# A change to a kernel

A Trainium2 kernel in raw Bass. Each change is traced through the code before it is run; then its result is given, and at the end why.

## The inputs

The reference program's inputs, by name, type and shape:

~~~text
L0_attn_x: float32 [4, 1024, 128]
L0_attn_Wq: float32 [128, 128]
L0_attn_bq: float32 [128]
L0_attn_Wk: float32 [128, 128]
L0_attn_bk: float32 [128]
L0_attn_Wv: float32 [128, 128]
L0_attn_bv: float32 [128]
L0_attn_Wo: float32 [128, 128]
L0_attn_bo: float32 [128]
L0_attn_beta: float32 [16]
L0_attn_t: float32 [16]
L0_attn_ln_w: float32 [128]
L0_attn_ln_b: float32 [128]
L0_ffn_gate_w: float32 [128, 8]
L0_ffn_gate_b: float32 [8]
L0_ffn_expert_w: float32 [8, 128, 128]
L0_ffn_expert_b: float32 [8, 128]
L1_attn_wq: float32 [128, 64]
L1_attn_bq: float32 [64]
L1_attn_wk: float32 [128, 64]
L1_attn_bk: float32 [64]
L1_attn_wv: float32 [128, 64]
L1_attn_bv: float32 [64]
L1_attn_wo: float32 [64, 128]
L1_attn_bo: float32 [128]
L1_ffn_Wq: float32 [128, 128]
L1_ffn_routers: float32 [255, 128]
L1_ffn_leaf_keys: float32 [256, 128]
L1_ffn_leaf_values: float32 [256, 128]
L1_ffn_Wout_w: float32 [128, 128]
L1_ffn_Wout_b: float32 [128]
~~~

## The kernel

This version passes the check below. Parts that the changes do not touch are left out, as marked.

~~~python
from contextlib import ExitStack
import concourse.bass as bass
from concourse import mybir
F32 = mybir.dt.float32
BF16 = mybir.dt.bfloat16
I32 = mybir.dt.int32
ALU = mybir.AluOpType
ACT = mybir.ActivationFunctionType
AX = mybir.AxisListType
P = 128
B, N, D = 4, 1024, 128
TB = N // P
NT = B * TB
H, DH = 16, 8
NH = B * H
HALF = 512
EPS = 1e-5
SIGN_OFF = 0x7FFFFFFF
E = 8
THRESHOLD = 0.1
DA = 64
DEPTH = 8
LEAVES = 2 ** DEPTH
NODES = LEAVES - 1
MASKED = -100000000000.0
PARTS = 3
TERMS = PARTS * PARTS * DH
MROW = 96
SIGMA_ROWS = 96
SLOTS = 3
TAU_RING = 8
MAG_RING = 3
VEC_COLS = 224
CHUNK = 2
SIG_RING = 8
CHUNK_LAG = 3
PV_LAG = 7
MAX_UNITS = [[0, 1], [2], [3], [4, 5], [6], [7], [], []]
MT_STEP, FT_STEP = 6, 7
COLS = DH + 1
PAIRS = [(kind, half) for kind in range(2) for half in range(2)]
def build(nc, a, out):
    with ExitStack() as ctx:
        def sb(name, shape, dt=F32):
            return ctx.enter_context(nc.sbuf_tensor(name, shape, dt))
        def dram(name, shape, dt):
            return nc.dram_tensor(name, shape, dt, kind="Internal").ap()
        w = {}
        w["ident"] = sb("ident", [P, P])
# ... lines 50 to 55 left out
        w["shape"] = sb("kernel_shape", [P, NH, 2])
# ... lines 57 to 76 left out
        for engine in ("dve", "pool", "sp", "pe"):
            w[f"{engine}_passed"] = ctx.enter_context(nc.semaphore(f"{engine}_passed"))
# ... lines 79 to 84 left out
def alone(eng, passed):
    eng.sem_inc(passed, 1)
def load_weights(nc, a, w):
    with ExitStack() as ctx:
        raw = ctx.enter_context(nc.sbuf_tensor("raw_w", [P, 4, D], F32))
        tree = ctx.enter_context(nc.sbuf_tensor("raw_tree", [P, 6, D], F32))
        tree_t = ctx.enter_context(nc.sbuf_tensor("tree_t", [P, 5, D], F32))
        turned_tree = ctx.enter_context(nc.psum_tensor("turned_tree", [P, 2, 4, D], F32))
        made = ctx.enter_context(nc.psum_tensor("made", [P, 2, 512], F32))
        tree_ready = ctx.enter_context(nc.semaphore("tree_ready"))
        made_ready = ctx.enter_context(nc.semaphore("made_ready"))
        loaded2 = ctx.enter_context(nc.semaphore("loaded2"))
        bt = ctx.enter_context(nc.sbuf_tensor("beta_t", [P, 4, H], F32))
        turned = ctx.enter_context(nc.psum_tensor("turned_w", [P, 4, D], F32))
        loaded = ctx.enter_context(nc.semaphore("loaded"))
        ident_ready = ctx.enter_context(nc.semaphore("ident_ready"))
        turned_ready = ctx.enter_context(nc.semaphore("turned_ready"))
        shape_step = ctx.enter_context(nc.semaphore("shape_step"))
        const_ready = ctx.enter_context(nc.semaphore("const_ready"))
# ... lines 104 to 183 left out
                dve.tensor_scalar(w["shape"][:, b * H:(b + 1) * H, 0], bt[:, 0, :], 2.0, None, ALU.mult)
                dve.tensor_tensor(w["shape"][:, b * H:(b + 1) * H, 1], bt[:, 2, :], bt[:, 3, :], ALU.add)
# ... lines 186 to 195 left out
def project_heads(nc, a, w):
    with ExitStack() as ctx:
        def sb(name, shape, dt=F32):
            return ctx.enter_context(nc.sbuf_tensor(name, shape, dt))
        def sem(name):
            return ctx.enter_context(nc.semaphore(name))
# ... lines 202 to 210 left out
        pt = ctx.enter_context(nc.psum_tensor("ps_turn", [P, 2, HALF], F32))
        pq = ctx.enter_context(nc.psum_tensor("ps_qk", [P, 2, 2, HALF], F32))
        pv = ctx.enter_context(nc.psum_tensor("ps_v", [P, 2, HALF], F32))
# ... lines 214 to 304 left out
        def _(pool):
            with pool.Fori(0, B) as b:
                pool.wait_ge(h_ready, b * TB + TB)
                xs = w["x"][:, bass.ds(b * TB, TB), :].rearrange("p t d -> p (t d)")
                pool.tensor_tensor(xs, xs, h[:, :, :].rearrange("p t d -> p (t d)"), ALU.add).then_inc(x_done, 1)
        @block.sync
        def _(sp):
            with sp.Fori(0, B) as b:
                for s, scratch in enumerate((w["q_parts"], w["k_parts"])):
                    sp.wait_ge(split_step, b * 10 + 5 * (s + 1))
                    for i in range(PARTS):
                        sp.dma_start(scratch[bass.ds(b * H, H), i], parts[:, s, i, :]).then_inc(stored, 16)
            sp.wait_ge(stored, 16 * n_stores * B)
def attend_heads(nc, a, w):
    with ExitStack() as ctx:
        def sb(name, shape, dt=F32):
            return ctx.enter_context(nc.sbuf_tensor(name, shape, dt))
        def ps(name, shape, dt=F32):
            return ctx.enter_context(nc.psum_tensor(name, shape, dt))
        def sem(name):
            return ctx.enter_context(nc.semaphore(name))
        qop = sb("q_operand", [P, SLOTS, N], BF16)
        kop = sb("k_operand", [P, SLOTS, N], BF16)
        vop = sb("v_operand", [P, SLOTS, TB, COLS])
        shape = sb("shape_operand", [P, SLOTS, 2])
        tau = sb("tau_weights", [P, TAU_RING, N])
        mag = sb("magnitudes", [P, MAG_RING, N])
        grown = sb("grown", [P, N - VEC_COLS])
        sig = sb("sigma_weights", [P, SIG_RING, N])
        halfmax = sb("half_max", [P, TB, 2])
        rowmax = sb("row_max", [P, TB])
        mrow = sb("max_rows", [TB, 2, P], BF16)
        sums = sb("sums", [P, HALF])
        rden = sb("rden", [P, 4, 4])
        scaled = sb("scaled", [P, 4, 4, DH])
        ps_tau = ps("ps_tau", [P, 2, 2, HALF])
        ps_sig = ps("ps_sig", [P, 2, HALF])
        ps_misc = ps("ps_misc", [P, HALF])
        ps_acc = ps("ps_acc", [P, HALF])
        idle_rows_ready = sem("idle_rows_ready")
        ops_loaded = [sem(f"ops_loaded{slot}") for slot in range(SLOTS)]
        head_copied = sem("head_copied")
        tau_ready, tau_done = sem("tau_scores_ready"), sem("tau_weights_ready")
        sig_ready, mag_ready = sem("sig_scores_ready"), sem("magnitudes_ready")
        grown_ready = sem("grown_ready")
        sqv_ready, sqp_ready = sem("vector_squares_ready"), sem("pool_squares_ready")
        ln_done, sig_done = sem("logs_ready"), sem("sigma_weights_ready")
        misc_ready, misc_done = sem("misc_ready"), sem("misc_read")
        max_ready, mrow_ready, mrow_loaded = sem("max_ready"), sem("mrow_ready"), sem("mrow_loaded")
        pv_done, sums_ready = sem("pv_done"), sem("sums_ready")
        norm_step = sem("norm_step")
        MAXIMA = 2 * TB + 1
        LOADED = 16 * (PARTS + 1)
        def misc_before(n, first):
            return MAXIMA if first else n * (MAXIMA + 1) + (MAXIMA - 1)
        def wait(eng, signal, value):
            if not isinstance(value, int) or value > 0:
                eng.wait_ge(signal, value)
        def heads(eng, head):
            for n in (0, 1):
                head(n, n % SLOTS, n // SLOTS, n == 0, False)
            with eng.Fori(0, (NH - 4) // SLOTS) as i:
                for k in range(2, 2 + SLOTS):
                    head(i * SLOTS + k, k % SLOTS, i + k // SLOTS, False, False)
            for n in (NH - 2, NH - 1):
                head(n, n % SLOTS, n // SLOTS, False, n == NH - 1)
        block = ctx.enter_context(nc.Block())
        @block.sync
        def _(sp):
            def load(n, slot):
                for i in range(PARTS):
                    sp.dma_start(qop[i * PARTS * DH:(i + 1) * PARTS * DH, slot, :],
                                 w["q_parts"][bass.ds(n, 1), i].to_broadcast([PARTS, DH, N]))\
                      .then_inc(ops_loaded[slot], 16)
                sp.dma_start(kop[0:TERMS, slot, :],
                             w["k_parts"][bass.ds(n, 1)].rearrange("o j d t -> (o j d) t").unsqueeze(0)
                             .to_broadcast([PARTS, PARTS * DH, N])).then_inc(ops_loaded[slot], 16)
            def rows(n, slot, misc_uses):
                sp.wait_ge(mrow_ready, n + 1)
                sp.dma_start(qop[MROW:MROW + 1, slot, :], mrow[:, 0, :]).then_inc(mrow_loaded, 16)
                sp.wait_ge(misc_done, misc_uses)
                sp.dma_start(qop[MROW + 1:MROW + 2, slot, :], mrow[:, 1, :]).then_inc(mrow_loaded, 16)
            def head(n, slot, turn, first, last):
                if isinstance(n, int) and n + 2 >= NH:
                    pass
                else:
                    wait(sp, sig_ready, n * (2 * TB))
                    alone(sp, w["sp_passed"])
                    wait(sp, tau_ready, n * TB)
                    alone(sp, w["sp_passed"])
                    load(n + 2, (slot + 2) % SLOTS)
                if not last:
                    rows(n + 1, (slot + 1) % SLOTS, misc_before(n, first) + MAXIMA)
            sp.wait_ge(idle_rows_ready, 3)
            load(0, 0)
            load(1, 1)
            rows(0, 0, MAXIMA)
            heads(sp, head)
        @block.tensor
        def _(pe):
            def score_halves(n, slot, u, before):
                for half in range(2):
                    wait(pe, misc_done, before + half)
                    pe.matmul(ps_misc[:, :], qop[0:SIGMA_ROWS, slot, u * P:(u + 1) * P],
                              kop[0:SIGMA_ROWS, slot, half * HALF:(half + 1) * HALF],
                              start=True, stop=True).then_inc(misc_ready, 1)
            def turn_maxima(n, before):
                pe.wait_ge(max_ready, n + 1)
                wait(pe, misc_done, before)
                pe.transpose(ps_misc[0:TB, 0:P], rowmax[:, :], w["ident"][:, :]).then_inc(misc_ready, 1)
            def turn_sums(n, before):
                pe.wait_ge(sums_ready, n + 1)
                wait(pe, misc_done, before)
                for t in range(4):
                    mm = pe.transpose(ps_misc[:, t * P:(t + 1) * P], sums[:, t * P:(t + 1) * P], w["ident"][:, :])
                mm.then_inc(misc_ready, 1)
            def weigh(n, slot, j, first):
                g = n * TB + j
                if j == 0:
                    wait(pe, sums_ready, n)
                    pe.wait_ge(head_copied, n * 2 + 1)
                pe.wait_ge(tau_done, g + 1)
                pe.wait_ge(sig_done, n * (TB // CHUNK) + (j // CHUNK + 1))
                for q, (kind, half) in enumerate(PAIRS):
                    at = (slot * TB + j)
                    weights = tau[:, at % TAU_RING] if kind == 0 else sig[:, at % SIG_RING]
                    mm = pe.matmul(ps_acc[32 * q:32 * q + COLS, :], vop[:, slot, j, :],
                                   weights[:, half * HALF:(half + 1) * HALF],
                                   start=(j == 0), stop=(j == TB - 1))
                mm.then_inc(pv_done, 1)
            def head(n, slot, turn, first, last):
                before = misc_before(n, first)
                used = 0
                for j in range(TB):
                    g = n * TB + j
                    keys = slice(j * P, (j + 1) * P)
                    def sigma_scores(half):
                        wait(pe, mag_ready, n * (2 * TB) + (2 * j - 1 + half))
                        pe.matmul(ps_sig[:, half, :], kop[0:SIGMA_ROWS, slot, keys],
                                  qop[0:SIGMA_ROWS, slot, half * HALF:(half + 1) * HALF],
                                  start=True, stop=True).then_inc(sig_ready, 1)
                    sigma_scores(0)
                    if j == 0:
                        pe.wait_ge(mrow_loaded, n * 32 + 32)
                    wait(pe, tau_done, n * TB + (j - 1))
                    for half in range(2):
                        mm = pe.matmul(ps_tau[:, j % 2, half, :], kop[:, slot, keys],
                                       qop[:, slot, half * HALF:(half + 1) * HALF], start=True, stop=True)
                    mm.then_inc(tau_ready, 1)
                    sigma_scores(1)
                    if not last:
                        if j == 0:
                            nxt = (slot + 1) % SLOTS
                            pe.wait_ge(ops_loaded[nxt], (turn + int(nxt == 0)) * LOADED + LOADED)
                        for u in MAX_UNITS[j]:
                            score_halves(n + 1, (slot + 1) % SLOTS, u, before + used)
                            used += 2
                        if j == MT_STEP:
                            turn_maxima(n + 1, before + used)
                            used += 1
                    if j == FT_STEP and not first:
                        turn_sums(n - 1, before + used)
                        used += 1
                    if j == TB - 1:
                        weigh(n, slot, 0, first)
                    elif not first:
                        weigh(n - 1, (slot - 1) % SLOTS, j + 1, first)
            pe.wait_ge(ops_loaded[0], LOADED)
            for u in range(TB):
                score_halves(0, 0, u, 2 * u)
            turn_maxima(0, 2 * TB)
            heads(pe, head)
            for j in range(1, TB):
                weigh(NH - 1, (NH - 1) % SLOTS, j, False)
            turn_sums(NH - 1, misc_before(NH - 1, False) + 1)
        @block.vector
        def _(dve):
            def half_maxima(u, before):
                for half in range(2):
                    dve.wait_ge(misc_ready, before + (half + 1))
                    dve.tensor_reduce(halfmax[:, u, half:half + 1], ps_misc[:, :], AX.X, ALU.max).then_inc(misc_done, 1)
            def maxima(n, before):
                dve.wait_ge(misc_done, before)
                dve.tensor_reduce(rowmax[:, :], halfmax[:, :, :], AX.X, ALU.max).then_inc(max_ready, 1)
            def split_maxima(n, before):
                dve.wait_ge(misc_ready, before + 1)
                wait(dve, mrow_loaded, n * 32)
                dve.tensor_scalar(mrow[:, 0, :], ps_misc[0:TB, 0:P], -1.0, None, ALU.mult).then_inc(mrow_ready, 1)
                dve.wait_ge(mrow_ready, n + 1)
                dve.scalar_tensor_tensor(out=mrow[:, 1, :], in0=ps_misc[0:TB, 0:P], scalar=-1.0, in1=mrow[:, 0, :],
                                         op0=ALU.mult, op1=ALU.subtract).then_inc(misc_done, 1)
            def take_sums(n):
                dve.wait_ge(pv_done, n * TB + TB)
                dve.tensor_copy(sums[:, :], ps_acc[:, :]).then_inc(sums_ready, 1)
            def normalise(n, before):
                m = ps_misc[:, :].rearrange("p (t g r) -> p t g r", t=4, g=4)
                dve.wait_ge(misc_ready, before)
                wait(dve, norm_step, n * 2)
                dve.reciprocal(rden[:, :, :], m[:, :, :, DH]).then_inc(norm_step, 1)
                dve.wait_ge(norm_step, n * 2 + 1)
                dve.tensor_tensor(scaled[:, :, :, :], m[:, :, :, 0:DH],
                                  rden[:, :, :].unsqueeze(3).to_broadcast([P, 4, 4, DH]), ALU.mult)\
                   .then_inc(misc_done, 1)
                dve.wait_ge(misc_done, before)
                s = scaled[:, :, :, :].rearrange("p t (k f) d -> p k f t d", k=2)
                dve.tensor_tensor(w["f"][:, bass.ds(n, 1), :, :].rearrange("p o (f t) d -> p (o f) t d", f=2),
                                  s[:, 0], s[:, 1], ALU.add).then_inc(norm_step, 1)
            def head(n, slot, turn, first, last):
                before = misc_before(n, first)
                used = 0
                dve.wait_ge(head_copied, n * 2 + 2)
                for j in range(TB):
                    at = slot * TB + j
                    def magnitude(half):
                        dve.wait_ge(sig_ready, n * (2 * TB) + (2 * j + half + 1))
                        if half == 0:
                            wait(dve, sqv_ready, n * TB + (j - MAG_RING + 1))
                            wait(dve, sqp_ready, n * TB + (j - MAG_RING + 1))
                        dve.tensor_scalar(mag[:, at % MAG_RING, half * HALF:(half + 1) * HALF].bitcast(I32),
                                          ps_sig[:, half, :].bitcast(I32), SIGN_OFF, None, ALU.bitwise_and)\
                           .then_inc(mag_ready, 1)
                    magnitude(0)
                    if j == 0 and not first and not (isinstance(n, int) and n == 1):
                        normalise(n - 2, before)
                    if j == FT_STEP and not first:
                        take_sums(n - 1)
                    magnitude(1)
                    if not last:
                        for u in MAX_UNITS[j]:
                            half_maxima(u, before + used)
                            used += 2
                            if u == TB - 1:
                                maxima(n + 1, before + used)
                    dve.wait_ge(mag_ready, n * (2 * TB) + (2 * j + 1))
                    wait(dve, pv_done, n * TB + (j - SIG_RING + 1))
                    u = mag[:, at % MAG_RING, 0:VEC_COLS]
                    dve.scalar_tensor_tensor(out=sig[:, at % SIG_RING, 0:VEC_COLS], in0=u, scalar=shape[:, slot, 0:1],
                                             in1=u, op0=ALU.add, op1=ALU.mult).then_inc(sqv_ready, 1)
                    if not last:
                        if j == MT_STEP:
                            split_maxima(n + 1, before + used)
                            used += 1
            dve.memset(ps_acc[:, :], 0.0)
            for u in range(TB):
                half_maxima(u, 2 * u)
            maxima(0, 2 * TB)
            split_maxima(0, 2 * TB)
            heads(dve, head)
            normalise(NH - 2, misc_before(NH - 1, False) + 1)
            take_sums(NH - 1)
            normalise(NH - 1, misc_before(NH - 1, False) + 2)
        @block.scalar
        def _(act):
            def chunk(n, slot, c):
                at = (slot * TB + c * CHUNK) % SIG_RING
                tile = sig[:, at:at + CHUNK, :]
                act.wait_ge(sqv_ready, n * TB + (c * CHUNK + CHUNK))
                act.wait_ge(sqp_ready, n * TB + (c * CHUNK + CHUNK))
                act.activation(tile, tile, ACT.Ln, bias=shape[:, slot, 1:2]).then_inc(ln_done, 1)
                act.wait_ge(ln_done, n * (TB // CHUNK) + (c + 1))
                act.activation(tile, tile, ACT.Exp, scale=-1.0).then_inc(sig_done, 1)
            def head(n, slot, turn, first, last):
                for j in range(TB):
                    at = slot * TB + j
                    act.wait_ge(tau_ready, n * TB + (j + 1))
                    wait(act, pv_done, n * TB + (j - TAU_RING + 1))
                    act.activation(tau[:, at % TAU_RING, :], ps_tau[:, j % 2, :, :].rearrange("p h q -> p (h q)"),
                                   ACT.Exp, scale=float(DH) ** -0.5).then_inc(tau_done, 1)
                    if j == 1 and not first:
                        chunk(n - 1, (slot - 1) % SLOTS, 3)
                    elif j % 2 == 1 and j > 1:
                        chunk(n, slot, (j - CHUNK_LAG) // CHUNK)
            act.preload_act_table_set("natural_log_exp_and_others")
            heads(act, head)
            chunk(NH - 1, (NH - 1) % SLOTS, 3)
        @block.gpsimd
        def _(pool):
            def copy_head(n, slot):
                pool.tensor_copy(vop[:, slot, :, :], w["v"][:, bass.ds(n, 1), :, :].rearrange("p o t c -> p (o t) c"))\
                    .then_inc(head_copied, 1)
                pool.tensor_copy(shape[:, slot, :], w["shape"][:, bass.ds(n, 1), :].rearrange("p o c -> p (o c)"))\
                    .then_inc(head_copied, 1)
            def head(n, slot, turn, first, last):
                for j in range(TB):
                    at = slot * TB + j
                    if j == 2 and not last:
                        if not first:
                            wait(pool, pv_done, (n - 1) * TB)
                        copy_head(n + 1, (slot + 1) % SLOTS)
                    pool.wait_ge(mag_ready, n * (2 * TB) + (2 * j + 2))
                    wait(pool, pv_done, n * TB + (j - SIG_RING + 1))
                    u = mag[:, at % MAG_RING, VEC_COLS:N]
                    wait(pool, sqp_ready, n * TB + j)
                    alone(pool, w["pool_passed"])
                    pool.tensor_scalar(grown[:, :], u, 1.0, shape[:, slot, 0:1], ALU.mult, ALU.add)\
                        .then_inc(grown_ready, 1)
                    pool.wait_ge(grown_ready, n * TB + (j + 1))
                    pool.tensor_tensor(sig[:, at % SIG_RING, VEC_COLS:N], u, grown[:, :], ALU.mult)\
                        .then_inc(sqp_ready, 1)
# ... lines 604 to 607 left out
            pool.wait_ge(idle_rows_ready, 3)
            copy_head(0, 0)
            heads(pool, head)
# ... lines 611 to 624 left out
def mix_experts(nc, w):
    with ExitStack() as ctx:
        def sb(name, shape, dt=F32):
            return ctx.enter_context(nc.sbuf_tensor(name, shape, dt))
        def sem(name):
            return ctx.enter_context(nc.semaphore(name))
# ... lines 631 to 648 left out
        ps_t = ctx.enter_context(nc.psum_tensor("ps_mt", [P, 2, HALF], F32))
        ps_y = ctx.enter_context(nc.psum_tensor("ps_my", [P, 2, HALF], F32))
        ps_e = ctx.enter_context(nc.psum_tensor("ps_me", [P, 2, 2, HALF], F32))
# ... lines 652 to 659 left out
        GATE = 11
# ... lines 661 to 726 left out
        def _(pool):
            with pool.Fori(0, B) as b:
                for g in range(2):
                    xs = w["x"][:, bass.ds(b * TB + 4 * g, 4), :]
                    pool.tensor_tensor(xs, xs, four(w["ln_b"]), ALU.add).then_inc(x_biased, 1)
# ... lines 732 to 799 left out
def attend_causal(nc, w):
    with ExitStack() as ctx:
        def sb(name, shape, dt=F32):
            return ctx.enter_context(nc.sbuf_tensor(name, shape, dt))
        def ps(name, shape, dt=F32):
            return ctx.enter_context(nc.psum_tensor(name, shape, dt))
        def sem(name):
            return ctx.enter_context(nc.semaphore(name))
# ... lines 808 to 846 left out
                def weigh(i):
                    dve.wait_ge(exp_ready, b * TB + (i + 1))
                    dve.reciprocal(inv[:, i:i + 1], total[:, i:i + 1]).then_inc(inv_ready, 1)
                    dve.wait_ge(inv_ready, b * TB + (i + 1))
                    dve.wait_ge(o_ready, b * TB + (i + 1))
                    dve.tensor_scalar(mixed[:, i % 2, :], ps_o[:, 0:DA], inv[:, i:i + 1], None, ALU.mult)\
                       .then_inc(mixed_ready, 1)
# ... lines 854 to 911 left out
        def _(pool):
            with pool.Fori(0, B) as b:
                pool.wait_ge(z_ready, b * TB + TB)
                for g in range(2):
                    xs = w["x"][:, bass.ds(b * TB + 4 * g, 4), :]
                    pool.tensor_tensor(xs, xs, four(w["bo1"]), ALU.add).then_inc(x_biased, 1)
# ... lines 918 to 986 left out
def descend_tree(nc, w, out):
    with ExitStack() as ctx:
        def sb(name, shape, dt=F32):
            return ctx.enter_context(nc.sbuf_tensor(name, shape, dt))
        def ps(name, shape, dt=F32):
            return ctx.enter_context(nc.psum_tensor(name, shape, dt))
        def sem(name):
            return ctx.enter_context(nc.semaphore(name))
# ... lines 995 to 1012 left out
        LEVELS = 2 * DEPTH
# ... lines 1014 to 1061 left out
        def _(pool):
            with pool.Fori(0, B) as b:
                pool.wait_ge(z_ready, b * TB + TB)
                for g in range(2):
                    xs = w["x"][:, bass.ds(b * TB + 4 * g, 4), :]
                    pool.tensor_tensor(xs, xs, four(w["bout"]), ALU.add).then_inc(x_biased, 1)
# ... lines 1068 to 1096 left out
        def _(sp):
            with sp.Fori(0, B) as b:
                sp.wait_ge(x_done, b * 2 + 2)
                sp.dma_start(out[bass.ds(b, 1)].rearrange("o (t p) d -> p (o t) d", p=P),
                             w["x"][:, bass.ds(b * TB, TB), :]).then_inc(stored, 16)
            sp.wait_ge(stored, 16 * B)
_INS = ["L0_attn_x"] + [f"L0_attn_{n}" for n in ("Wq", "bq", "Wk", "bk", "Wv", "bv", "Wo", "bo", "beta", "t", "ln_w", "ln_b")]\
# ... lines 1104 to 1106 left out
def kernel(**inputs):
# ... lines 1108 to 1112 left out
    for name in _INS:
        x = np.ascontiguousarray(inputs[name])
        arrays[f"in_{name}"] = x
        drams[name] = nc.dram_tensor(f"in_{name}", x.shape, mybir.dt.from_np(x.dtype), kind="ExternalInput").ap()
    out = nc.dram_tensor("out", (B, N, D), F32, kind="ExternalOutput").ap()
    build(nc, drams, out)
    result = run_bass_kernel_spmd(nc, [arrays], core_ids=[0])
    return result.results[0]["out"]
~~~

## The check

Each version is built for the chip and then run in the instruction-level simulator with its race detector on. The run must end, and the outputs must be finite and agree with the reference within bounds. A version can fail by a data race, a semaphore race, a deadlock, NaN or inf, wrong values, a read of memory that it has not written, or a refusal by the build. The simulator fills memory that was never written with NaN and refuses most reads of bytes that still belong to an earlier tile.

## Change 1, to the kernel above

~~~diff
--- before.py
+++ after.py
@@ -28,15 +28,17 @@
 MROW = 96
 SIGMA_ROWS = 96
 SLOTS = 3
-TAU_RING = 8
+TAU_SHIFT = 3
+TAU_RING = 6
 MAG_RING = 3
-VEC_COLS = 224
+VEC_COLS = 152
 CHUNK = 2
-SIG_RING = 8
+SIG_RING = 12
 CHUNK_LAG = 3
 PV_LAG = 7
-MAX_UNITS = [[0, 1], [2], [3], [4, 5], [6], [7], [], []]
-MT_STEP, FT_STEP = 6, 7
+MT_STEP, FT_STEP = 1, 3
+SUMS_STEP = 7
+LOOPS = (NH - 1) // SLOTS - 1
 COLS = DH + 1
 PAIRS = [(kind, half) for kind in range(2) for half in range(2)]
 def build(nc, a, out):
@@ -329,14 +331,14 @@
         shape = sb("shape_operand", [P, SLOTS, 2])
         tau = sb("tau_weights", [P, TAU_RING, N])
         mag = sb("magnitudes", [P, MAG_RING, N])
+        run = sb("running_max", [P, SLOTS, N])
         grown = sb("grown", [P, N - VEC_COLS])
         sig = sb("sigma_weights", [P, SIG_RING, N])
-        halfmax = sb("half_max", [P, TB, 2])
         rowmax = sb("row_max", [P, TB])
         mrow = sb("max_rows", [TB, 2, P], BF16)
         sums = sb("sums", [P, HALF])
         rden = sb("rden", [P, 4, 4])
-        scaled = sb("scaled", [P, 4, 4, DH])
+        quotient = sb("quotient", [P, 4, 2, DH])
         ps_tau = ps("ps_tau", [P, 2, 2, HALF])
         ps_sig = ps("ps_sig", [P, 2, HALF])
         ps_misc = ps("ps_misc", [P, HALF])
@@ -345,29 +347,38 @@
         ops_loaded = [sem(f"ops_loaded{slot}") for slot in range(SLOTS)]
         head_copied = sem("head_copied")
         tau_ready, tau_done = sem("tau_scores_ready"), sem("tau_weights_ready")
-        sig_ready, mag_ready = sem("sig_scores_ready"), sem("magnitudes_ready")
+        sig_ready, mag_ready, run_ready = sem("sig_scores_ready"), sem("magnitudes_ready"), sem("running_max_ready")
         grown_ready = sem("grown_ready")
         sqv_ready, sqp_ready = sem("vector_squares_ready"), sem("pool_squares_ready")
         ln_done, sig_done = sem("logs_ready"), sem("sigma_weights_ready")
         misc_ready, misc_done = sem("misc_ready"), sem("misc_read")
-        max_ready, mrow_ready, mrow_loaded = sem("max_ready"), sem("mrow_ready"), sem("mrow_loaded")
+        mrow_ready, mrow_loaded = sem("mrow_ready"), sem("mrow_loaded")
         pv_done, sums_ready = sem("pv_done"), sem("sums_ready")
         norm_step = sem("norm_step")
-        MAXIMA = 2 * TB + 1
         LOADED = 16 * (PARTS + 1)
-        def misc_before(n, first):
-            return MAXIMA if first else n * (MAXIMA + 1) + (MAXIMA - 1)
+        def misc_before(s):
+            return 0 if isinstance(s, int) and s <= 1 else s * 4 - 5
+        def known(value):
+            return isinstance(value, int)
         def wait(eng, signal, value):
-            if not isinstance(value, int) or value > 0:
+            if not known(value) or value > 0:
                 eng.wait_ge(signal, value)
-        def heads(eng, head):
-            for n in (0, 1):
-                head(n, n % SLOTS, n // SLOTS, n == 0, False)
-            with eng.Fori(0, (NH - 4) // SLOTS) as i:
-                for k in range(2, 2 + SLOTS):
-                    head(i * SLOTS + k, k % SLOTS, i + k // SLOTS, False, False)
-            for n in (NH - 2, NH - 1):
-                head(n, n % SLOTS, n // SLOTS, False, n == NH - 1)
+        def stages(eng, stage):
+            for s in range(SLOTS):
+                stage(s, s, 0)
+            with eng.Fori(0, LOOPS) as i:
+                for k in range(SLOTS, 2 * SLOTS):
+                    stage(i * SLOTS + k, k % SLOTS, i + k // SLOTS)
+            for s in range((LOOPS + 1) * SLOTS, NH + 2):
+                stage(s, s % SLOTS, s // SLOTS)
+        def at(s, low, high):
+            return not known(s) or low <= s <= high
+        def tau_tile(s, slot, j):
+            back = 1 if j >= TAU_SHIFT else 2
+            if not at(s, back, NH - 1 + back):
+                return None
+            tile = (j - TAU_SHIFT) % TB
+            return s - back, (slot - back) % SLOTS, tile, s * TB + (tile - back * TB)
         block = ctx.enter_context(nc.Block())
         @block.sync
         def _(sp):
@@ -380,112 +391,106 @@
                              w["k_parts"][bass.ds(n, 1)].rearrange("o j d t -> (o j d) t").unsqueeze(0)
                              .to_broadcast([PARTS, PARTS * DH, N])).then_inc(ops_loaded[slot], 16)
             def rows(n, slot, misc_uses):
-                sp.wait_ge(mrow_ready, n + 1)
+                wait(sp, mrow_ready, n + 1)
                 sp.dma_start(qop[MROW:MROW + 1, slot, :], mrow[:, 0, :]).then_inc(mrow_loaded, 16)
-                sp.wait_ge(misc_done, misc_uses)
+                wait(sp, misc_done, misc_uses)
                 sp.dma_start(qop[MROW + 1:MROW + 2, slot, :], mrow[:, 1, :]).then_inc(mrow_loaded, 16)
-            def head(n, slot, turn, first, last):
-                if isinstance(n, int) and n + 2 >= NH:
-                    pass
-                else:
-                    wait(sp, sig_ready, n * (2 * TB))
+            def stage(s, slot, turn):
+                if at(s, 1, NH):
+                    rows(s - 1, (slot - 1) % SLOTS, misc_before(s) + 3)
+                if at(s, 2, NH - 2):
+                    wait(sp, tau_ready, s * TB - TB)
                     alone(sp, w["sp_passed"])
-                    wait(sp, tau_ready, n * TB)
-                    alone(sp, w["sp_passed"])
-                    load(n + 2, (slot + 2) % SLOTS)
-                if not last:
-                    rows(n + 1, (slot + 1) % SLOTS, misc_before(n, first) + MAXIMA)
+                    load(s + 1, (slot + 1) % SLOTS)
             sp.wait_ge(idle_rows_ready, 3)
-            load(0, 0)
-            load(1, 1)
-            rows(0, 0, MAXIMA)
-            heads(sp, head)
+            for n in range(SLOTS):
+                load(n, n)
+            stages(sp, stage)
         @block.tensor
         def _(pe):
-            def score_halves(n, slot, u, before):
-                for half in range(2):
-                    wait(pe, misc_done, before + half)
-                    pe.matmul(ps_misc[:, :], qop[0:SIGMA_ROWS, slot, u * P:(u + 1) * P],
-                              kop[0:SIGMA_ROWS, slot, half * HALF:(half + 1) * HALF],
-                              start=True, stop=True).then_inc(misc_ready, 1)
-            def turn_maxima(n, before):
-                pe.wait_ge(max_ready, n + 1)
+            def turn_running(slot, half, before):
                 wait(pe, misc_done, before)
+                for t in range(4):
+                    q = half * HALF + t * P
+                    mm = pe.transpose(ps_misc[:, t * P:(t + 1) * P], run[:, slot, q:q + P], w["ident"][:, :])
+                mm.then_inc(misc_ready, 1)
+            def turn_maxima(before):
+                pe.wait_ge(misc_done, before)
                 pe.transpose(ps_misc[0:TB, 0:P], rowmax[:, :], w["ident"][:, :]).then_inc(misc_ready, 1)
-            def turn_sums(n, before):
-                pe.wait_ge(sums_ready, n + 1)
-                wait(pe, misc_done, before)
+            def turn_sums(v, before):
+                pe.wait_ge(sums_ready, v + 1)
+                pe.wait_ge(misc_done, before)
                 for t in range(4):
                     mm = pe.transpose(ps_misc[:, t * P:(t + 1) * P], sums[:, t * P:(t + 1) * P], w["ident"][:, :])
                 mm.then_inc(misc_ready, 1)
-            def weigh(n, slot, j, first):
-                g = n * TB + j
+            def weigh(v, slot, j):
                 if j == 0:
-                    wait(pe, sums_ready, n)
-                    pe.wait_ge(head_copied, n * 2 + 1)
-                pe.wait_ge(tau_done, g + 1)
-                pe.wait_ge(sig_done, n * (TB // CHUNK) + (j // CHUNK + 1))
+                    wait(pe, sums_ready, v)
+                    if at(v, 0, NH - 1):
+                        pe.wait_ge(head_copied, v * 2 + 2)
+                kinds = []
+                if at(v, 1, NH):
+                    pe.wait_ge(tau_done, v * TB + (j - TB + 1))
+                    kinds.append(0)
+                if at(v, 0, NH - 1):
+                    pe.wait_ge(sig_done, v * (TB // CHUNK) + (j // CHUNK + 1))
+                    kinds.append(1)
                 for q, (kind, half) in enumerate(PAIRS):
-                    at = (slot * TB + j)
-                    weights = tau[:, at % TAU_RING] if kind == 0 else sig[:, at % SIG_RING]
-                    mm = pe.matmul(ps_acc[32 * q:32 * q + COLS, :], vop[:, slot, j, :],
-                                   weights[:, half * HALF:(half + 1) * HALF],
-                                   start=(j == 0), stop=(j == TB - 1))
+                    if kind in kinds:
+                        tile = slot * TB + j
+                        weights = tau[:, (tile - TB) % TAU_RING] if kind == 0 else sig[:, tile % SIG_RING]
+                        mm = pe.matmul(ps_acc[32 * q:32 * q + COLS, :], vop[:, (slot - 1 + kind) % SLOTS, j, :],
+                                       weights[:, half * HALF:(half + 1) * HALF],
+                                       start=(j == 0), stop=(j == TB - 1))
                 mm.then_inc(pv_done, 1)
-            def head(n, slot, turn, first, last):
-                before = misc_before(n, first)
-                used = 0
+            def stage(s, slot, turn):
+                before = misc_before(s)
                 for j in range(TB):
-                    g = n * TB + j
                     keys = slice(j * P, (j + 1) * P)
                     def sigma_scores(half):
-                        wait(pe, mag_ready, n * (2 * TB) + (2 * j - 1 + half))
+                        wait(pe, run_ready, s * (2 * TB) + (2 * j - 1 + half))
                         pe.matmul(ps_sig[:, half, :], kop[0:SIGMA_ROWS, slot, keys],
                                   qop[0:SIGMA_ROWS, slot, half * HALF:(half + 1) * HALF],
                                   start=True, stop=True).then_inc(sig_ready, 1)
-                    sigma_scores(0)
-                    if j == 0:
-                        pe.wait_ge(mrow_loaded, n * 32 + 32)
-                    wait(pe, tau_done, n * TB + (j - 1))
-                    for half in range(2):
-                        mm = pe.matmul(ps_tau[:, j % 2, half, :], kop[:, slot, keys],
-                                       qop[:, slot, half * HALF:(half + 1) * HALF], start=True, stop=True)
-                    mm.then_inc(tau_ready, 1)
-                    sigma_scores(1)
-                    if not last:
+                    if at(s, 0, NH - 1):
                         if j == 0:
-                            nxt = (slot + 1) % SLOTS
-                            pe.wait_ge(ops_loaded[nxt], (turn + int(nxt == 0)) * LOADED + LOADED)
-                        for u in MAX_UNITS[j]:
-                            score_halves(n + 1, (slot + 1) % SLOTS, u, before + used)
-                            used += 2
+                            pe.wait_ge(ops_loaded[slot], turn * LOADED + LOADED)
+                        sigma_scores(0)
+                    elif j == 0 and at(s, NH, NH):
+                        pe.wait_ge(run_ready, 2 * TB * NH)
+                    if j == 0 and at(s, 1, NH):
+                        turn_running((slot - 1) % SLOTS, 0, before)
+                    if tile := tau_tile(s, slot, j):
+                        head, head_slot, of, g = tile
+                        if of == 0:
+                            pe.wait_ge(mrow_loaded, head * 32 + 32)
+                        wait(pe, tau_done, g - 1)
+                        for half in range(2):
+                            mm = pe.matmul(ps_tau[:, of % 2, half, :], kop[:, head_slot, of * P:(of + 1) * P],
+                                           qop[:, head_slot, half * HALF:(half + 1) * HALF], start=True, stop=True)
+                        mm.then_inc(tau_ready, 1)
+                    if at(s, 0, NH - 1):
+                        sigma_scores(1)
+                    if j < PV_LAG:
+                        if at(s, 1, NH + 1):
+                            weigh(s - 1, (slot - 1) % SLOTS, j - PV_LAG + TB)
+                    elif at(s, 0, NH):
+                        weigh(s, slot, j - PV_LAG)
+                    if at(s, 1, NH):
+                        if j == 0:
+                            turn_running((slot - 1) % SLOTS, 1, before + 1)
                         if j == MT_STEP:
-                            turn_maxima(n + 1, before + used)
-                            used += 1
-                    if j == FT_STEP and not first:
-                        turn_sums(n - 1, before + used)
-                        used += 1
-                    if j == TB - 1:
-                        weigh(n, slot, 0, first)
-                    elif not first:
-                        weigh(n - 1, (slot - 1) % SLOTS, j + 1, first)
-            pe.wait_ge(ops_loaded[0], LOADED)
-            for u in range(TB):
-                score_halves(0, 0, u, 2 * u)
-            turn_maxima(0, 2 * TB)
-            heads(pe, head)
-            for j in range(1, TB):
-                weigh(NH - 1, (NH - 1) % SLOTS, j, False)
-            turn_sums(NH - 1, misc_before(NH - 1, False) + 1)
+                            turn_maxima(before + 2)
+                    if j == FT_STEP and at(s, 2, NH + 1):
+                        turn_sums(s - 2, before + (3 if at(s, 0, NH) else 0))
+            stages(pe, stage)
+            turn_sums(NH, misc_before(NH + 1) + 1)
         @block.vector
         def _(dve):
-            def half_maxima(u, before):
-                for half in range(2):
-                    dve.wait_ge(misc_ready, before + (half + 1))
-                    dve.tensor_reduce(halfmax[:, u, half:half + 1], ps_misc[:, :], AX.X, ALU.max).then_inc(misc_done, 1)
-            def maxima(n, before):
-                dve.wait_ge(misc_done, before)
-                dve.tensor_reduce(rowmax[:, :], halfmax[:, :, :], AX.X, ALU.max).then_inc(max_ready, 1)
+            def half_maxima(half, before):
+                dve.wait_ge(misc_ready, before + 1)
+                dve.tensor_reduce(rowmax[:, 4 * half:4 * half + 4],
+                                  ps_misc[:, :].rearrange("p (t k) -> p t k", t=4), AX.X, ALU.max).then_inc(misc_done, 1)
             def split_maxima(n, before):
                 dve.wait_ge(misc_ready, before + 1)
                 wait(dve, mrow_loaded, n * 32)
@@ -493,121 +498,139 @@
                 dve.wait_ge(mrow_ready, n + 1)
                 dve.scalar_tensor_tensor(out=mrow[:, 1, :], in0=ps_misc[0:TB, 0:P], scalar=-1.0, in1=mrow[:, 0, :],
                                          op0=ALU.mult, op1=ALU.subtract).then_inc(misc_done, 1)
-            def take_sums(n):
-                dve.wait_ge(pv_done, n * TB + TB)
+            def take_sums(v):
+                dve.wait_ge(pv_done, v * TB + TB)
                 dve.tensor_copy(sums[:, :], ps_acc[:, :]).then_inc(sums_ready, 1)
-            def normalise(n, before):
+            def normalise(v, before):
                 m = ps_misc[:, :].rearrange("p (t g r) -> p t g r", t=4, g=4)
-                dve.wait_ge(misc_ready, before)
-                wait(dve, norm_step, n * 2)
+                def result(n):
+                    return w["f"][:, bass.ds(n, 1), :, :].rearrange("p o (f t) d -> p t (o f) d", f=2)
+                dve.wait_ge(misc_ready, before + 1)
+                wait(dve, norm_step, v * 3)
                 dve.reciprocal(rden[:, :, :], m[:, :, :, DH]).then_inc(norm_step, 1)
-                dve.wait_ge(norm_step, n * 2 + 1)
-                dve.tensor_tensor(scaled[:, :, :, :], m[:, :, :, 0:DH],
-                                  rden[:, :, :].unsqueeze(3).to_broadcast([P, 4, 4, DH]), ALU.mult)\
-                   .then_inc(misc_done, 1)
-                dve.wait_ge(misc_done, before)
-                s = scaled[:, :, :, :].rearrange("p t (k f) d -> p k f t d", k=2)
-                dve.tensor_tensor(w["f"][:, bass.ds(n, 1), :, :].rearrange("p o (f t) d -> p (o f) t d", f=2),
-                                  s[:, 0], s[:, 1], ALU.add).then_inc(norm_step, 1)
-            def head(n, slot, turn, first, last):
-                before = misc_before(n, first)
-                used = 0
-                dve.wait_ge(head_copied, n * 2 + 2)
+                dve.wait_ge(norm_step, v * 3 + 1)
+                sigma_over = rden[:, :, 2:4].unsqueeze(3).to_broadcast([P, 4, 2, DH])
+                tau_over = rden[:, :, 0:2].unsqueeze(3).to_broadcast([P, 4, 2, DH])
+                if at(v, 0, NH - 1):
+                    dve.tensor_tensor(result(v), m[:, :, 2:4, 0:DH], sigma_over, ALU.mult).then_inc(norm_step, 1)
+                if at(v, 1, NH):
+                    ins = dve.tensor_tensor(quotient[:, :, :, :], m[:, :, 0:2, 0:DH], tau_over, ALU.mult)
+                    ins.then_inc(misc_done, 1)
+                    dve.wait_ge(misc_done, before + 1)
+                    dve.tensor_tensor(result(v - 1), result(v - 1), quotient[:, :, :, :], ALU.add).then_inc(norm_step, 1)
+                else:
+                    dve.wait_ge(norm_step, v * 3 + 2)
+                    dve.tensor_copy(quotient[:, 0, 0, 0:1], rden[:, 0, 2:3]).then_inc(norm_step, 1)
+                    dve.sem_inc(misc_done, 1)
+            def stage(s, slot, turn):
+                before = misc_before(s)
+                if at(s, 0, NH - 1):
+                    dve.wait_ge(head_copied, s * 2 + 1)
                 for j in range(TB):
-                    at = slot * TB + j
+                    tile = slot * TB + j
                     def magnitude(half):
-                        dve.wait_ge(sig_ready, n * (2 * TB) + (2 * j + half + 1))
+                        dve.wait_ge(sig_ready, s * (2 * TB) + (2 * j + half + 1))
                         if half == 0:
-                            wait(dve, sqv_ready, n * TB + (j - MAG_RING + 1))
-                            wait(dve, sqp_ready, n * TB + (j - MAG_RING + 1))
-                        dve.tensor_scalar(mag[:, at % MAG_RING, half * HALF:(half + 1) * HALF].bitcast(I32),
+                            wait(dve, sqv_ready, s * TB + (j - MAG_RING + 1))
+                            wait(dve, sqp_ready, s * TB + (j - MAG_RING + 1))
+                        cols = slice(half * HALF, (half + 1) * HALF)
+                        dve.tensor_scalar(mag[:, tile % MAG_RING, cols].bitcast(I32),
                                           ps_sig[:, half, :].bitcast(I32), SIGN_OFF, None, ALU.bitwise_and)\
                            .then_inc(mag_ready, 1)
-                    magnitude(0)
-                    if j == 0 and not first and not (isinstance(n, int) and n == 1):
-                        normalise(n - 2, before)
-                    if j == FT_STEP and not first:
-                        take_sums(n - 1)
-                    magnitude(1)
-                    if not last:
-                        for u in MAX_UNITS[j]:
-                            half_maxima(u, before + used)
-                            used += 2
-                            if u == TB - 1:
-                                maxima(n + 1, before + used)
-                    dve.wait_ge(mag_ready, n * (2 * TB) + (2 * j + 1))
-                    wait(dve, pv_done, n * TB + (j - SIG_RING + 1))
-                    u = mag[:, at % MAG_RING, 0:VEC_COLS]
-                    dve.scalar_tensor_tensor(out=sig[:, at % SIG_RING, 0:VEC_COLS], in0=u, scalar=shape[:, slot, 0:1],
-                                             in1=u, op0=ALU.add, op1=ALU.mult).then_inc(sqv_ready, 1)
-                    if not last:
+                        if j == 0:
+                            dve.tensor_copy(run[:, slot, cols], ps_sig[:, half, :]).then_inc(run_ready, 1)
+                        else:
+                            dve.wait_ge(run_ready, s * (2 * TB) + (2 * j - 1 + half))
+                            dve.tensor_tensor(run[:, slot, cols], ps_sig[:, half, :], run[:, slot, cols], ALU.max)\
+                               .then_inc(run_ready, 1)
+                    if at(s, 0, NH - 1):
+                        magnitude(0)
+                    if j == SUMS_STEP and at(s, 1, NH + 1):
+                        take_sums(s - 1)
+                    if j == 0 and at(s, 1, NH):
+                        half_maxima(0, before)
+                    if at(s, 0, NH - 1):
+                        magnitude(1)
+                    if at(s, 1, NH):
+                        if j == 0:
+                            half_maxima(1, before + 1)
                         if j == MT_STEP:
-                            split_maxima(n + 1, before + used)
-                            used += 1
+                            split_maxima(s - 1, before + 2)
+                    if j == FT_STEP and at(s, 2, NH + 1):
+                        normalise(s - 2, before + (3 if at(s, 0, NH) else 0))
+                    if at(s, 0, NH - 1):
+                        dve.wait_ge(mag_ready, s * (2 * TB) + (2 * j + 1))
+                        wait(dve, pv_done, s * TB + (j - SIG_RING + 1))
+                        u = mag[:, tile % MAG_RING, 0:VEC_COLS]
+                        dve.scalar_tensor_tensor(out=sig[:, tile % SIG_RING, 0:VEC_COLS], in0=u,
+                                                 scalar=shape[:, slot, 0:1], in1=u, op0=ALU.add, op1=ALU.mult)\
+                           .then_inc(sqv_ready, 1)
             dve.memset(ps_acc[:, :], 0.0)
-            for u in range(TB):
-                half_maxima(u, 2 * u)
-            maxima(0, 2 * TB)
-            split_maxima(0, 2 * TB)
-            heads(dve, head)
-            normalise(NH - 2, misc_before(NH - 1, False) + 1)
-            take_sums(NH - 1)
-            normalise(NH - 1, misc_before(NH - 1, False) + 2)
+            stages(dve, stage)
+            normalise(NH, misc_before(NH + 1) + 1)
         @block.scalar
         def _(act):
             def chunk(n, slot, c):
-                at = (slot * TB + c * CHUNK) % SIG_RING
-                tile = sig[:, at:at + CHUNK, :]
+                first = (slot * TB + c * CHUNK) % SIG_RING
+                tile = sig[:, first:first + CHUNK, :]
                 act.wait_ge(sqv_ready, n * TB + (c * CHUNK + CHUNK))
                 act.wait_ge(sqp_ready, n * TB + (c * CHUNK + CHUNK))
                 act.activation(tile, tile, ACT.Ln, bias=shape[:, slot, 1:2]).then_inc(ln_done, 1)
                 act.wait_ge(ln_done, n * (TB // CHUNK) + (c + 1))
                 act.activation(tile, tile, ACT.Exp, scale=-1.0).then_inc(sig_done, 1)
-            def head(n, slot, turn, first, last):
+            def stage(s, slot, turn):
                 for j in range(TB):
-                    at = slot * TB + j
-                    act.wait_ge(tau_ready, n * TB + (j + 1))
-                    wait(act, pv_done, n * TB + (j - TAU_RING + 1))
-                    act.activation(tau[:, at % TAU_RING, :], ps_tau[:, j % 2, :, :].rearrange("p h q -> p (h q)"),
-                                   ACT.Exp, scale=float(DH) ** -0.5).then_inc(tau_done, 1)
-                    if j == 1 and not first:
-                        chunk(n - 1, (slot - 1) % SLOTS, 3)
-                    elif j % 2 == 1 and j > 1:
-                        chunk(n, slot, (j - CHUNK_LAG) // CHUNK)
+                    if tile := tau_tile(s, slot, j):
+                        head, head_slot, of, g = tile
+                        act.wait_ge(tau_ready, g + 1)
+                        wait(act, pv_done, g + (TB - TAU_RING + 1))
+                        act.activation(tau[:, (head_slot * TB + of) % TAU_RING, :],
+                                       ps_tau[:, of % 2, :, :].rearrange("p h q -> p (h q)"),
+                                       ACT.Exp, scale=float(DH) ** -0.5).then_inc(tau_done, 1)
+                    if j % CHUNK == 1:
+                        c = (j - CHUNK_LAG) // CHUNK
+                        if c >= 0:
+                            if at(s, 0, NH - 1):
+                                chunk(s, slot, c)
+                        elif at(s, 1, NH):
+                            chunk(s - 1, (slot - 1) % SLOTS, c + TB // CHUNK)
             act.preload_act_table_set("natural_log_exp_and_others")
-            heads(act, head)
-            chunk(NH - 1, (NH - 1) % SLOTS, 3)
+            stages(act, stage)
         @block.gpsimd
         def _(pool):
-            def copy_head(n, slot):
-                pool.tensor_copy(vop[:, slot, :, :], w["v"][:, bass.ds(n, 1), :, :].rearrange("p o t c -> p (o t) c"))\
-                    .then_inc(head_copied, 1)
+            def copy_shape(n, slot):
                 pool.tensor_copy(shape[:, slot, :], w["shape"][:, bass.ds(n, 1), :].rearrange("p o c -> p (o c)"))\
                     .then_inc(head_copied, 1)
-            def head(n, slot, turn, first, last):
+            def stage(s, slot, turn):
+                if not at(s, 0, NH - 1):
+                    return
                 for j in range(TB):
-                    at = slot * TB + j
-                    if j == 2 and not last:
-                        if not first:
-                            wait(pool, pv_done, (n - 1) * TB)
-                        copy_head(n + 1, (slot + 1) % SLOTS)
-                    pool.wait_ge(mag_ready, n * (2 * TB) + (2 * j + 2))
-                    wait(pool, pv_done, n * TB + (j - SIG_RING + 1))
-                    u = mag[:, at % MAG_RING, VEC_COLS:N]
-                    wait(pool, sqp_ready, n * TB + j)
+                    tile = slot * TB + j
+                    if j == 2:
+                        if at(s, 2, NH):
+                            wait(pool, pv_done, s * TB - TB)
+                            alone(pool, w["pool_passed"])
+                        pool.tensor_copy(vop[:, slot, :, :], w["v"][:, bass.ds(s, 1), :, :]
+                                         .rearrange("p o t c -> p (o t) c")).then_inc(head_copied, 1)
+                        if at(s, 0, NH - 2):
+                            copy_shape(s + 1, (slot + 1) % SLOTS)
+                    pool.wait_ge(mag_ready, s * (2 * TB) + (2 * j + 2))
+                    wait(pool, pv_done, s * TB + (j - SIG_RING + 1))
+                    u = mag[:, tile % MAG_RING, VEC_COLS:N]
+                    wait(pool, sqp_ready, s * TB + j)
                     alone(pool, w["pool_passed"])
                     pool.tensor_scalar(grown[:, :], u, 1.0, shape[:, slot, 0:1], ALU.mult, ALU.add)\
                         .then_inc(grown_ready, 1)
-                    pool.wait_ge(grown_ready, n * TB + (j + 1))
-                    pool.tensor_tensor(sig[:, at % SIG_RING, VEC_COLS:N], u, grown[:, :], ALU.mult)\
+                    pool.wait_ge(grown_ready, s * TB + (j + 1))
+                    pool.tensor_tensor(sig[:, tile % SIG_RING, VEC_COLS:N], u, grown[:, :], ALU.mult)\
                         .then_inc(sqp_ready, 1)
             pool.memset(qop[:, :, :], 0.0).then_inc(idle_rows_ready, 1)
             pool.memset(kop[:, :, :], 0.0).then_inc(idle_rows_ready, 1)
             pool.wait_ge(idle_rows_ready, 2)
             pool.memset(kop[MROW:MROW + 2, :, :], 1.0).then_inc(idle_rows_ready, 1)
             pool.wait_ge(idle_rows_ready, 3)
-            copy_head(0, 0)
-            heads(pool, head)
+            copy_shape(0, 0)
+            stages(pool, stage)
 def take_stats(dve, tile_of, stats, mv, stats_ready, mv_ready, before, passed):
     for t in range(TB):
         dve.bn_stats(stats[:, t, :], tile_of(t)).then_inc(stats_ready, 1)
~~~

### Trace

1. Diff in order.
   - Constants: `TAU_SHIFT = 3`, `TAU_RING` 8→6, `VEC_COLS` 224→152, `SIG_RING` 8→12, `MT_STEP, FT_STEP = 1, 3`, `SUMS_STEP = 7`, `LOOPS`.
   - Buffers: `run` is added, `halfmax` goes, and `scaled` becomes `quotient`.
   - Semaphores: `run_ready` replaces `max_ready`.
   - Helpers: `misc_before` is rewritten, and `known`, `stages`, `at` and `tau_tile` are new.
   - SP: `rows` moves to the next stage and `load` runs one stage ahead.
   - PE: `turn_running` replaces `score_halves`. Tau lags sigma, and group v of `ps_acc` holds sigma of head v with tau of head v-1.
   - DVE: running maximum, new `normalise`, `take_sums` at j=7.
   - ACT: tau through `tau_tile`. Pool: `vop` copied at its own stage, shape one ahead.

2. Loop ranges. `LOOPS = 63//3 - 1 = 20`, so the stages are 0..2, then 3..62 in the loop, then 63, 64, 65. A symbolic s makes every `at` true. For 3..62 all the ranges used, including `at(s, 2, NH - 2)` up to 62, really are true. Loads are 0,1,2 and then 3..63, each once.

3. Space. The attention buffers are about 6144+6144+864+24+24576+12288+12288+3488+49152+2048 plus roughly 900, near 118 KB per partition, about 20 KB more than before. The full total cannot be formed, since `build` is partly left out. PSUM is 4+2+1+1 = 8 banks, unchanged.

4. `ps_misc` counts. Stage 1 makes 3 uses, stages 2..64 make 4, and stage 65 makes one plus the tail. `misc_before` gives 0, 3, 7, ..., 251 at 64 and 255 at 65. Stage 2: halves at 4 and 5, maxima at 6, sums at 7, which matches `s*4-5` at s=3. The tail uses 256 and 257. PE waits for the previous read each time, so the bank alternates between engines.

5. Is `run` complete when turned? In stage s, `sigma_scores(0)` at j=0 waits `run_ready` 16s-1, the last half-0 update of head s-1. `sigma_scores(1)` waits 16s before half 1 is turned. Stage 64 waits 1024. DVE's own wait for tile j is 16s+2j-1+half, the previous update of that half. The maximum over key tiles, transposed and reduced over 128, is a maximum per query in column 4*half+t. The meaning is kept. Each DVE instruction has one PSUM tensor input.

6. Is `ps_sig` overwritten while the magnitude still reads it? PE waits `run_ready`, incremented by the instruction after the magnitude on DVE's queue. The Trainium skill's "PSUM — Partial Sum Buffer" calls the VectorE queue strict FIFO, and the later read of the same half needs its own completion. The passing memset of `ps_acc` likewise reaches PE only through a later DVE increment, so the chain is tracked in that form.

7. Tau ring. Tile g is drawn at global step g+11; PV index w is at step w+7. Slot reuse waits `pv_done` g+3, meaning PV index g+2, which is the index of tile g-6 in its group (g-6+8). It is issued at step g+9, before step g+11. 24 divides by 6, and the reader's `(tile - TB) % TAU_RING` gives the same slot: slot 0, j=0 gives -8%6=4, and head slot 2 gives 16%6=4.

8. Sigma ring. 24 divides by 12. Reuse waits w-11, PV index w-12, issued at step w-5. Chunks start at even slots and end by 12. ACT runs chunk 0 at j=3 and chunk 3 at j=1 of the next stage; PV of tile 0 is at j=7 and of tile 6 at j=5 of the next stage. No cycle appears.

9. Operand slots. `load(s+1)` waits `tau_ready` 8(s-1), hence head s-2 is finished, the head whose slot it overwrites. At s=2 head 3 overwrites head 0 after 8 tau tiles, the last at stage 2, j=2. PE at stage 3 needs `ops_loaded[0]` 128, which follows. Rows 96 and 97 of head n are written after that same wait, and tau waits `mrow_loaded` 32*head+32 at j=3, after the split at j=1.

10. Pool copies. `head_copied` goes 1 (shape 0), 2 (v 0), 3 (shape 1), so shape s is at 2s+1 and v s is at 2s+2, as waited. `vop` slot s%3 last serves tau of head s-3 in group s-2; the wait is 8(s-1). The shape slot of head s-2 is also free then, because group s-2 needed its last `sig_done`.

11. Sums. `take_sums(s-1)` at j=7 waits 8s, whose last PV is at j=6. PE's `weigh(s, slot, 0)` follows and waits `sums_ready` s. DVE reaches it after magnitude(0), which PE has already fed. At stage 65, `take_sums(64)` waits 520, reached at j=6. No deadlock.

12. First group, v=0. `at(v, 1, NH)` is false for integer 0, so `kinds = [1]` and only q=2,3 are written: rows 64..72 and 96..104 of `ps_acc`. Rows 0..8 and 32..40 keep `dve.memset(ps_acc[:, :], 0.0)`. `take_sums(0)` copies all 128 rows, and `turn_sums(0)` transposes them. So `m[:, :, 0:2, DH]`, from rows 8 and 40, is exactly 0.0.

13. What does `normalise(0)` do with these zeros? `dve.reciprocal(rden[:, :, :], m[:, :, :, DH])` covers all four g with no condition on v. For g=0 and 1 it computes 1/0 = inf in eight of the sixteen values on every partition. This happens at stage 2, j=3, on every schedule. Before the change every group had all four kinds from its first tile, so no denominator was zero.

14. Does the inf spread? `sigma_over` reads `rden[:, :, 2:4]`, and the dummy copy reads `rden[:, 0, 2:3]`. Neither takes the infinite values, and `normalise(1)` overwrites them after `norm_step` 3. `w["f"]` stays finite. The inf is therefore intermediate only, and it matters if values on the way are checked. At v=64 the sigma quadrants hold group 63's nonzero sums, so their reciprocal is finite.

15. `norm_step`: v=0 adds 3 (reciprocal, product, copy), v=1..63 add 3, and v=64 adds 2 at the end. `sem_inc(misc_done, 1)` follows `norm_step` 2, with the product read done; PE's sums turn had already waited for before+3, so no older increment is open. `result(v)` and its inputs are [P,4,2,8].

16. Weighing. Ordering, rings, counts and slots all close. One thing remains: a certain inf written into `rden` by the first group's reciprocal of memset zeros. Final outputs would not carry it, so a check of outputs alone would pass. A check of every instruction's result would stop there, at stage 2. The forecast leans to the inf on the way, with a pass as the near alternative.

Verdict before the run: it produces NaN or inf (chance of passing: 43 in 100).

### Result

The version passed the check.

## Why change 1 passed

A near version failed with a data race:

~~~text
RaceCondition: Serialization hazard (Pool instruction with Q7 core 0 writing SBUF partitions 96-111 then Pool instruction with Q7 core 6 writing SBUF partitions 96-111): the earlier instruction is Pool instruction #22 and engine Pool is only synchronized with Pool instructions through #21 when the current instruction issues; two Q7 cores both reading, or both writing, the same 16 SBUF partitions at the same time can corrupt data and hang the Pool engine (seen on trn2 hardware). Make the Pool engine wait for the earlier instruction's completion before it issues the current one.
Earlier instruction:
[cut]
~~~

From that version to this one:

~~~diff
--- before.py
+++ after.py
@@ -629,4 +629,5 @@
             pool.wait_ge(idle_rows_ready, 2)
             pool.memset(kop[MROW:MROW + 2, :, :], 1.0).then_inc(idle_rows_ready, 1)
+            pool.wait_ge(idle_rows_ready, 3)
             copy_shape(0, 0)
             stages(pool, stage)
~~~

The weak place is the start of the Pool queue. `pool.memset(kop[MROW:MROW + 2, :, :], 1.0)` starts at partition 96, and Q7 cores are counted from the operand's start partition (a settled fact), so core 0 writes there. The next compute instruction is `copy_shape(0, 0)`. Its `shape[:, slot, :]` starts at partition 0, so core 6 writes partitions 96-111. The two write different bytes, but two cores are on one 16-partition block.

The rule comes from the message: two cores both writing the same 16 partitions can corrupt data and hang Pool. The Trainium skill's GPSIMD page adds that consecutive Pool instructions are no barrier between cores.

`pool.wait_ge(idle_rows_ready, 3)` protects this. Each of the three memsets adds 1 on completion, so 3 needs all of them. The near version lacks only that line. Its wait for 2 covers the two full memsets, which fits "synchronized ... through #21". The partition-96 memset is likely #22, and the shape copy is likely the instruction that meets it. The kernel before the change had the same wait in front of `copy_head(0, 0)`.

The new rings also hold. Tau tile g waits for `pv_done` g+3, and a sigma tile waits for the product 12 tiles earlier. The passing run agrees; it settles nothing about the chip.

The trace in hindsight. Step 16 went wrong: it turned step 13's inf into the forecast. By the code, `dve.reciprocal(rden[:, :, :], m[:, :, :, DH])` does meet zeros for g=0 and 1 of group 0. Step 14 itself showed that these values are never read: the sigma product takes `rden[:, :, 2:4]`, the copy takes `rden[:, 0, 2:3]`, and the next reciprocal overwrites the rest. The step assumed, without support, that a scratch inf which nothing reads is rejected. The passing version still has it, and the run did not stop there. The check as stated asks only that the outputs be finite, and the pass agrees with that.

No step visited the Pool startup. Step 10 counted `head_copied` from `copy_shape(0, 0)` onward but did not compare its start partition with the memset at `MROW` = 96. The printed `pool.wait_ge(idle_rows_ready, 3)` between them closes that risk. Step 16's "Ordering, rings, counts and slots all close" was therefore wider than the work done. The ring, slot, `ps_misc` and `norm_step` numbers recount correctly.

To carry over. When a change replaces the Pool instruction that follows one starting at another partition, check that a completion wait stands between them, even if their bytes differ. Before forecasting a failure from an intermediate inf that a VectorE instruction writes, follow it to a reader.
